# A change to a kernel

A Trainium2 kernel in Tile. Each change is traced through the code before it is run; then its result is given, and at the end why.

## The inputs

From the reference program:

~~~python
kernel_name = 'mk_adj_preln_d2_adj_1024_c7a37e'
def setup_inputs(seed: int = 0):
    np.random.seed(seed)
    _w = jnp.asarray
    def _rec_inputs():
        import jax
        import jax.numpy as jnp
        _gk = jax.random.key(seed)
        x = 7.22e-05 + 1 * jax.random.normal(jax.random.fold_in(_gk, 1), (2708, 1024), jnp.float32)
        _w = (1.0 + jnp.arange(2708, dtype=jnp.float32)) ** -0.5
        _w = _w / _w.mean()
        _pij = jnp.clip(0.0118168 * _w[:, None] * _w[None, :], 0.0, 1.0)
        _a = jax.random.uniform(jax.random.fold_in(_gk, 2), (2708, 2708)) < _pij
        adj = _a.astype(jnp.int32)
        return x, adj
    x, adj = _rec_inputs()
    def _L0_gnn_setup():
        import jax, jax.numpy as jnp
        import numpy as np
        N, D, O = (8192, 1024, 1024)
        key = jax.random.key(seed)
        ks = jax.random.split(key, 6)
        s = 1.0 / np.sqrt(D)
        x = jax.random.normal(ks[0], (N, D), dtype=jnp.float32)
        adj = jax.random.randint(ks[1], (N, N), 0, 2, dtype=jnp.int32)
        Wf = jax.random.normal(ks[2], (D, D), dtype=jnp.float32) * s
        Wg = jax.random.normal(ks[3], (D, D), dtype=jnp.float32) * s
        W = jax.random.normal(ks[4], (D, O), dtype=jnp.float32) * s
        bf = jnp.zeros((D,), dtype=jnp.float32)
        bg = jnp.zeros((D,), dtype=jnp.float32)
        bW = jnp.zeros((O,), dtype=jnp.float32)
        return {'x': x, 'adj': adj, 'Wf': Wf, 'bf': bf, 'Wg': Wg, 'bg': bg, 'W': W, 'bW': bW}
    _L0_gnn_all = _L0_gnn_setup()
    _L0_gnn_in = {k: v for k, v in _L0_gnn_all.items() if k in ('Wf', 'bf', 'Wg', 'bg', 'W', 'bW', )}
    del _L0_gnn_all
    def _L1_gnn_setup():
        import jax, jax.numpy as jnp
        import numpy as np
        N = 8192
        F_IN = 1024
        F_OUT = 1024
        ALPHA = 0.2
        NEG_INF = -9000000000000000.0
        key = jax.random.key(seed)
        k0, k1, k2, k3, k4 = jax.random.split(key, 5)
        input = jax.random.normal(k0, (N, F_IN), dtype=jnp.float32)
        W = jax.random.normal(k1, (F_IN, F_OUT), dtype=jnp.float32) * np.sqrt(2.0 / (F_IN + F_OUT)).astype(np.float32)
        a1 = jax.random.normal(k2, (F_OUT, 1), dtype=jnp.float32) * 0.05
        a2 = jax.random.normal(k3, (F_OUT, 1), dtype=jnp.float32) * 0.05
        adj = jax.random.randint(k4, (N, N), 0, 2, dtype=jnp.int32)
        return {'input': input, 'adj': adj, 'W': W, 'a1': a1, 'a2': a2}
    _L1_gnn_all = _L1_gnn_setup()
    _L1_gnn_in = {k: v for k, v in _L1_gnn_all.items() if k in ('W', 'a1', 'a2', )}
    del _L1_gnn_all
    return {
        "x": x,
        "adj": adj,
        "L0_gnn_Wf": _L0_gnn_in["Wf"],
        "L0_gnn_bf": _L0_gnn_in["bf"],
        "L0_gnn_Wg": _L0_gnn_in["Wg"],
        "L0_gnn_bg": _L0_gnn_in["bg"],
        "L0_gnn_W": _L0_gnn_in["W"],
        "L0_gnn_bW": _L0_gnn_in["bW"],
        "L1_gnn_W": _L1_gnn_in["W"],
        "L1_gnn_a1": _L1_gnn_in["a1"],
        "L1_gnn_a2": _L1_gnn_in["a2"],
    }
~~~

## The kernel

This version passes the check below. Lines that stand in the diff are not repeated here, as marked.

~~~python
from contextlib import ExitStack
import concourse.bass as bass
import concourse.tile as tile
from concourse import mybir
from concourse.masks import make_identity
from concourse._compat import with_exitstack
FP = mybir.dt.float32
BF = mybir.dt.bfloat16
I32 = mybir.dt.int32
AF = mybir.ActivationFunctionType
OP = mybir.AluOpType
AX = mybir.AxisListType
BIG = 2.0 ** 100
EPS = 1e-5
# ... lines 15 to 20 stand in the diff
    tc: tile.TileContext,
    x: bass.AP,
    adj: bass.AP,
    wf: bass.AP,
    bf: bass.AP,
    wg: bass.AP,
    bg: bass.AP,
    w0: bass.AP,
    bw: bass.AP,
    w1: bass.AP,
    a1: bass.AP,
    a2: bass.AP,
    out: bass.AP,
):
# ... lines 35 to 60 stand in the diff
    def slot(name, shape=(P, W), dt=FP):
        return slots.tile(list(shape), dt, tag="slot", name=name)
    def bank(name, shape=(P, W), dt=FP):
# ... lines 64 to 73 stand in the diff
    identb = consts.tile([P, P], BF, name="identb")
    nc.vector.tensor_copy(identb, ident)
    eps = consts.tile([P, 1], FP, name="eps")
    nc.vector.memset(eps, EPS)
    ones = consts.tile([P, 1], FP, name="ones")
    nc.vector.memset(ones, 1.0)
    flip = [0]
# ... lines 81 to 93 stand in the diff
        for cl in cols:
            n = cl.shape[0]
# ... lines 96 to 107 stand in the diff
            for k in range(NC):
                ps = bank("wT_ps")
                for i in range(4):
                    nc.tensor.transpose(ps[:, i * P:(i + 1) * P],
# ... lines 112 to 139 stand in the diff
            ps = bank("M_ps")
            for k in range(NC):
                nc.tensor.matmul(ps, wfT[k][a // 4][:, (a % 4) * P:(a % 4 + 1) * P], wgT[k][b],
# ... lines 143 to 148 stand in the diff
            nc.vector.bn_stats(st[:n, i], xt[:n, i * (D // 2):(i + 1) * (D // 2)])
        mv = stats.tile([P, 2], FP, name="mv")
        nc.vector.bn_aggr(mv[:n], st[:n].rearrange("p a b -> p (a b)"))
        rs = stats.tile([P, 1], FP, name="rs")
        nc.scalar.activation(rs[:n], mv[:n, 1:2], AF.Sqrt, bias=eps[:n])
# ... lines 154 to 163 stand in the diff
            ht = row("h")
            if n < P:
# ... lines 166 to 179 stand in the diff
            ps = bank("h_ps")
            o = 0
            for ht, (_, n) in zip(hts, panels[p]):
                nc.tensor.transpose(ps[:, o:o + n], ht[:n, c * P:(c + 1) * P], ident[:n, :n])
# ... lines 184 to 202 stand in the diff
            for s in range(0, N, 2 * W):
                cw = min(2 * W, N - s)
                a = rows_.tile([P, 2 * W], I32, tag="row", name="adj_i")
                nc.sync.dma_start(a[:n, :cw], adj[r0:r0 + n, s:s + cw])
                m = slot("nm", (P, 2 * W), BF)
# ... lines 208 to 240 stand in the diff
        m = stats.tile([P, 4], FP, name="mcol")
        nc.vector.memset(m, 0.0)
        o = 0
        for i, (_, n) in enumerate(panels[p]):
            nc.tensor.transpose(ps[:n, i * P:i * P + P], acc[:, o:o + n], ident)
            nc.vector.tensor_reduce(m[:n, i:i + 1], ps[:n, i * P:i * P + P], AX.X, OP.max)
            o += n
        return m
    def column_sum_inverse(p, acc):
        ps = bank("sum_ps")
        r = stats.tile([P, 4], FP, name="rcol")
        o = 0
        for i, (_, n) in enumerate(panels[p]):
            nc.tensor.matmul(ps[:n, i:i + 1], acc[:, o:o + n], ones, start=True, stop=True)
# ... lines 255 to 397 stand in the diff
    def take_softmax(p):
        got["sm"] = softmax(p, got["S"], got["m"])
    def take_sums(p, sm):
# ... lines 401 to 428 stand in the diff
        w = width[p]
# ... lines 430 to 476 stand in the diff
def kernel(**inputs):
    import numpy as _np
    import concourse.bacc as _bacc
    import concourse.tile as _tile
    from concourse import mybir as _mybir
    from concourse.bass_utils import run_bass_kernel_spmd as _run
    nc = _bacc.Bacc("TRN2", target_bir_lowering=False, num_devices=1)
    arrays, args = {}, []
    for name in _INS:
        a = _np.ascontiguousarray(inputs[name])
        arrays[f"in_{name}_dram"] = a
        args.append(nc.dram_tensor(f"in_{name}_dram", a.shape, _mybir.dt.from_np(a.dtype), kind="ExternalInput").ap())
    for i, (shape, dtype) in enumerate(_OUTS):
        dt = _mybir.dt.from_np(_np.dtype(dtype))
        args.append(nc.dram_tensor(f"out_{i}_dram", shape, dt, kind="ExternalOutput").ap())
    with _tile.TileContext(nc) as tc:
        kernel_body(tc, *args)
    r = _run(nc, [arrays], core_ids=[0])
    got = tuple(r.results[0][f"out_{i}_dram"] for i in range(len(_OUTS)))
    return got[0]
~~~

## The check

Each version is built for the chip and then run in the instruction-level simulator with its race detector on. The run must end, and the outputs must be finite and agree with the reference within bounds. A version can fail by a data race, a semaphore race, a deadlock, NaN or inf, wrong values, a read of memory that it has not written, or a refusal by the build. The simulator fills memory that was never written with NaN and refuses most reads of bytes that still belong to an earlier tile. Tile gives a tile its slot at its first write; tiles of one tag take their slots in the order in which the code first writes them, while other ready work may be reordered; a deadlock over slots is found when the kernel is built. The race detector takes semaphore waits and drains, with what follows from them, as order. Queue order serves between TensorE's matmuls and transposes, except in the row-tile case below; on another engine it does not order a compute instruction's write after an earlier compute instruction's read, whatever the distance. It also counts as data races, when nothing orders them, two engines on one PSUM bank and 32-partition quadrant, reads included; two matmuls from different row tiles of one tiling mode into one bank and quadrant; and two Pool instructions in which different Q7 cores both read or both write the same 16 partitions, the cores being counted from each operand's start partition. A wait on an engine's compute instruction covers its earlier compute instructions. Most reads of SBUF or PSUM bytes last written under another tensor's name are refused, padding included.

## Change 1, to the kernel above

~~~diff
--- before.py
+++ after.py
@@ -15,6 +15,8 @@
 ALPHA = 0.2
 P = 128
 W = 512
+H = W // 2
+M1, M2, M3, M5, M6, M7, M4 = range(7)
 @with_exitstack
 def kernel_body(
     ctx: ExitStack,
@@ -35,26 +37,41 @@
     nc = tc.nc
     N, D = x.shape
     NC = D // P
-    tiles, panels = [], []
-    left = list(range(0, N, W))
-    n_full = (N // (2 * W)) * 2
-    for p in range(n_full):
-        panels.append([(p * W + i * P, P) for i in range(W // P)])
-    rest, at = N - n_full * W, n_full * W
-    halves = [rest - rest // 2, rest // 2] if rest > W else [rest] if rest else []
-    for hw in halves:
-        panels.append([(at + o, min(P, hw - o)) for o in range(0, hw, P)])
-        at += hw
-    for pt in panels:
-        tiles += pt
+    NH = NC // 2
+    NP = -(-N // W)
+    NP += NP % 2
+    left, panels, at = N, [], 0
+    full = (N - 1) // (2 * W) if N % (2 * W) else N // (2 * W)
+    widths = [W] * (2 * full)
+    rest = N - sum(widths)
+    if rest:
+        assert rest % 2 == 0
+        widths += [rest // 2] * 2
+    for w in widths:
+        assert w % 2 == 0
+        panels.append([(at + o, min(P, w - o)) for o in range(0, w, P)])
+        at += w
+    tiles = [t for q in panels for t in q]
     NT, NP = len(tiles), len(panels)
     first = [sum(len(q) for q in panels[:p]) for p in range(NP)]
-    col0 = [pt[0][0] for pt in panels]
-    width = [sum(n for _, n in pt) for pt in panels]
+    width = widths
+    pair_panels = []
+    p = 0
+    while p < NP:
+        if p + 3 < NP and widths[p] == widths[p + 3]:
+            pair_panels += [(p, p + 2), (p + 1, p + 3)]
+            p += 4
+        else:
+            pair_panels.append((p, p + 1))
+            p += 2
+    pairs = [(first[a] + i, first[b] + i) for a, b in pair_panels for i in range(len(panels[a]))]
+    NQ = len(pairs)
+    pair_of = {t: (q, k) for q, ts in enumerate(pairs) for k, t in enumerate(ts)}
+    rows_of = [tiles[a][1] for a, _ in pairs]
     consts = ctx.enter_context(tc.tile_pool(name="consts", bufs=1))
-    slots = ctx.enter_context(tc.tile_pool(name="slots", bufs=74))
+    slots = ctx.enter_context(tc.tile_pool(name="slots", bufs=82))
     strm = ctx.enter_context(tc.tile_pool(name="strm", bufs=3))
-    rows_ = ctx.enter_context(tc.tile_pool(name="rows", bufs=6))
+    rows_ = ctx.enter_context(tc.tile_pool(name="rows", bufs=5))
     stats = ctx.enter_context(tc.tile_pool(name="stats", bufs=4))
     psum = ctx.enter_context(tc.tile_pool(name="psum", bufs=8, space=bass.MemoryType.PSUM))
     dram = ctx.enter_context(tc.tile_pool(name="dram", bufs=1, space=bass.MemoryType.DRAM))
@@ -64,10 +81,11 @@
         return psum.tile(list(shape), dt, tag="bank", name=name)
     def row(name):
         return rows_.tile([P, D], FP, tag="row", name=name)
-    hT_d = [dram.tile([P, NC, P], FP, name=f"hT_d{t}") for t in range(NT)]
-    q_d = [dram.tile([P, NC, W], FP, name=f"q_d{p}") for p in range(NP)]
-    h_d = [dram.tile([P, NC, NT, P], FP, name=f"h{l}_d") for l in range(2)]
-    mk_d = [dram.tile([P, NT, W], BF, name=f"mk_d{p}") for p in range(NP)]
+    hs_d = [dram.tile([P, 7, len(panels[a]), NH, P], FP, name=f"hs_d{i}") for i, (a, _) in enumerate(pair_panels)]
+    q_d = [dram.tile([P, 7, NH, H], FP, name=f"q_d{p}") for p in range(NP)]
+    hg_d = [dram.tile([P, 7, NH, NQ, P], FP, name=f"hg{l}_d") for l in range(2)]
+    h_d = [[dram.tile([P, D], FP, name=f"h{l}_d{t}") for t in range(NT)] for l in range(2)]
+    mk_d = [dram.tile([P, NQ, 2, W], BF, name=f"mk_d{p}") for p in range(NP)]
     x1_d = [dram.tile([P, D], FP, name=f"x1_d{t}") for t in range(NT)]
     ident = consts.tile([P, P], FP, name="ident")
     make_identity(nc, ident)
@@ -81,13 +99,30 @@
     def copy(o, i):
         flip[0] ^= 1
         (nc.vector.tensor_copy if flip[0] else nc.scalar.copy)(o, i)
+    later, credit = [], [0.0]
+    def behind(us):
+        credit[0] = min(credit[0] + us, 2 * us)
+        while later and credit[0] > 0:
+            cost, go = later.pop(0)
+            credit[0] -= cost
+            go()
+    def flush():
+        while later:
+            later.pop(0)[1]()
     def row_to_all(v, name):
         t = row(name)
         nc.sync.dma_start(t, bass.AP(tensor=v.tensor, offset=v.offset, ap=[[0, P], [1, D]]))
         return t
-    def dot(o, a, b):
-        junk = row("junk")
-        nc.vector.scalar_tensor_tensor(junk[:o.shape[0]], a, 1.0, b, op0=OP.mult, op1=OP.mult, accum_out=o)
+    def dot2(o, ws, b):
+        n = o.shape[0]
+        part = stats.tile([P, 2], FP, name="part")
+        for e in range(2):
+            junk = slot("junk")
+            nc.vector.scalar_tensor_tensor(junk[:n], ws[e], 1.0, b[e], op0=OP.mult, op1=OP.mult,
+                                           accum_out=part[:n, e:e + 1])
+        nc.vector.tensor_add(o, part[:n, 0:1], part[:n, 1:2])
+    def halves(t, n=P):
+        return [t[:n, e * W:(e + 1) * W] for e in range(2)]
     def spread(o, cols):
         ps = bank("sp_ps")
         w = 0
@@ -96,12 +131,12 @@
             nc.tensor.transpose(ps[:, w:w + n], cl.to_broadcast([n, P]), ident[:n, :n])
             w += n
         copy(o, ps[:, :w])
+    def sub(o, a, b):
+        nc.vector.tensor_tensor(o, a, b, OP.subtract)
     def load_half(w, c, e, name):
         t = slot(name)
         nc.sync.dma_start(t, w[c * P:(c + 1) * P, e * W:(e + 1) * W])
         return t
-    def load_rows(w, name):
-        return [[load_half(w, c, e, f"{name}{c}_{e}") for e in range(2)] for c in range(NC)]
     def transposed(ws, name):
         res = [[slot(f"{name}T{k}_{a}") for a in range(2)] for k in range(NC)]
         for a in range(2):
@@ -112,28 +147,19 @@
                                         ws[4 * a + i][k // 4][:, (k % 4) * P:(k % 4 + 1) * P], ident)
                 copy(res[k][a], ps)
         return res
+    wf_s = [[load_half(wf, c, e, f"wf{c}_{e}") for e in range(2)] for c in range(NC)]
     bfb, bgb = row_to_all(bf, "bfb"), row_to_all(bg, "bgb")
-    wf_s = load_rows(wf, "wf")
-    wg_s = load_rows(wg, "wg")
-    def dot2(o, ws, b):
-        part = stats.tile([P, 2], FP, name="part")
-        for e in range(2):
-            junk = slot("junk2")
-            nc.vector.scalar_tensor_tensor(junk, ws[e], 1.0, b[:, e * W:(e + 1) * W], op0=OP.mult, op1=OP.mult,
-                                           accum_out=part[:, e:e + 1])
-        nc.vector.tensor_add(o, part[:, 0:1], part[:, 1:2])
+    wg_s = [[load_half(wg, c, e, f"wg{c}_{e}") for e in range(2)] for c in range(NC)]
     u = consts.tile([P, NC], FP, name="u")
     v = consts.tile([P, NC], FP, name="v")
+    c0 = consts.tile([P, 1], FP, name="c0")
     wfT = transposed(wf_s, "wf")
     wgT = transposed(wg_s, "wg")
     for c in range(NC):
-        dot2(u[:, c:c + 1], wg_s[c], bfb)
-        dot2(v[:, c:c + 1], wf_s[c], bgb)
-    c0 = consts.tile([P, 1], FP, name="c0")
-    dot(c0, bfb, bgb)
-    vb = [slot(f"vb{g}") for g in range(2)]
-    for g in range(2):
-        spread(vb[g], [v[:, 4 * g + i:4 * g + i + 1] for i in range(4)])
+        dot2(v[:, c:c + 1], wf_s[c], halves(bgb))
+    for c in range(NC):
+        dot2(u[:, c:c + 1], wg_s[c], halves(bfb))
+    dot2(c0, halves(bfb), halves(bgb))
     M = [[None, None] for _ in range(NC)]
     for a in range(NC):
         for b in range(2):
@@ -143,6 +169,9 @@
                                  start=(k == 0), stop=(k == NC - 1))
             M[a][b] = slot(f"M{a}_{b}")
             copy(M[a][b], ps)
+    vb = [slot(f"vb{g}") for g in range(2)]
+    for g in range(2):
+        spread(vb[g], [v[:, 4 * g + i:4 * g + i + 1] for i in range(4)])
     def normalize(ht, xt, n):
         st = stats.tile([P, 2, 6], FP, name="bn")
         for i in range(2):
@@ -154,10 +183,26 @@
         nc.vector.reciprocal(rs[:n], rs[:n])
         nc.vector.tensor_scalar(ht[:n], xt[:n], mv[:n, 0:1], rs[:n], op0=OP.subtract, op1=OP.mult)
         nc.vector.tensor_scalar(ht[:n], ht[:n], 0.0, None, op0=OP.max)
-    def store_h(l, t, ht, n):
-        nc.gpsimd.dma_start(h_d[l][:, :, t, :], ht.rearrange("p (c q) -> p c q", q=P))
-    nr = consts.tile([P, NT], FP, name="nr")
-    for p in range(NP):
+    def left_sums(a11, a12, a21, a22):
+        s = [slot(f"ls{i}") for i in range(4)]
+        s1, s2, s3, s4 = (t[:, :a11.shape[1]] for t in s)
+        nc.vector.tensor_add(s1, a21, a22)
+        sub(s2, s1, a11)
+        sub(s3, a11, a21)
+        sub(s4, a12, s2)
+        return {M1: a11, M2: a12, M3: s4, M4: a22, M5: s1, M6: s2, M7: s3}
+    def pair_h(l, t, hb):
+        q, k = pair_of[t]
+        if not k:
+            nc.gpsimd.dma_start(h_d[l][t], hb)
+            return
+        ha = row("ha")
+        nc.sync.dma_start(ha, h_d[l][pairs[q][0]])
+        ls = left_sums(ha[:, :W], hb[:, :W], ha[:, W:], hb[:, W:])
+        for m, s in ls.items():
+            nc.gpsimd.dma_start(hg_d[l][:, m, :, q, :], s.rearrange("p (c d) -> p c d", d=P))
+    r_ = consts.tile([P, NT], FP, name="r")
+    def transposed_h(p):
         hts = []
         for i, (r0, n) in enumerate(panels[p]):
             t = first[p] + i
@@ -166,14 +211,9 @@
                 nc.vector.memset(ht, 0.0)
             nc.sync.dma_start(ht[:n], x[r0:r0 + n, :])
             normalize(ht, ht, n)
-            store_h(0, t, ht, n)
-            part = stats.tile([P, 2], FP, name="part")
-            for e in range(2):
-                junk = slot("junk2")
-                nc.vector.scalar_tensor_tensor(junk[:n], ht[:n, e * W:(e + 1) * W], 1.0, vb[e][:n], op0=OP.mult,
-                                               op1=OP.mult, accum_out=part[:n, e:e + 1])
-            nc.vector.tensor_add(nr[:n, t:t + 1], part[:n, 0:1], part[:n, 1:2])
-            nc.vector.tensor_scalar(nr[:n, t:t + 1], nr[:n, t:t + 1], c0[:n], -1.0, op0=OP.add, op1=OP.mult)
+            dot2(r_[:n, t:t + 1], halves(ht, n), [vb[e][:n] for e in range(2)])
+            nc.vector.tensor_add(r_[:n, t:t + 1], r_[:n, t:t + 1], c0[:n])
+            pair_h(0, t, ht)
             hts.append(ht)
         hp = []
         for c in range(NC):
@@ -184,19 +224,41 @@
                 o += n
             hp.append(slot(f"hp{c}"))
             copy(hp[c][:, :o], ps[:, :o])
-            o = 0
-            for i, (_, n) in enumerate(panels[p]):
-                nc.gpsimd.dma_start(hT_d[first[p] + i][:, c, :n], hp[c][:, o:o + n])
-                o += n
+        return hp
+    def pair_hT(i, ha, hb):
+        a, w = pair_panels[i][0], width[pair_panels[i][0]]
+        nt, part = w // P, w % P
+        for c in range(NH):
+            ls = left_sums(ha[c][:, :w], ha[c + NH][:, :w], hb[c][:, :w], hb[c + NH][:, :w])
+            for m, s in ls.items():
+                nc.gpsimd.dma_start(hs_d[i][:, m, :nt, c, :], s[:, :nt * P].rearrange("p (t j) -> p t j", j=P))
+                if part:
+                    nc.gpsimd.dma_start(hs_d[i][:, m, nt, c, :part], s[:, nt * P:])
+    def project_q(p, hp):
         w = width[p]
+        h = w // 2
+        qs = []
         for b in range(NC):
             ps = bank("q_ps")
             for k in range(NC):
                 nc.tensor.matmul(ps[:, :w], M[k][b // 4][:, (b % 4) * P:(b % 4 + 1) * P], hp[k][:, :w],
                                  start=(k == 0), stop=(k == NC - 1))
-            qt = slot("q_ev")
-            nc.scalar.activation(qt[:, :w], ps[:, :w], AF.Identity, bias=u[:, b:b + 1])
-            nc.gpsimd.dma_start(q_d[p][:, b, :w], qt[:, :w])
+            qs.append(slot(f"q{b}"))
+            nc.scalar.activation(qs[b][:, :w], ps[:, :w], AF.Identity, bias=u[:, b:b + 1])
+        for c in range(NH):
+            lo, hi = qs[c], qs[c + NH]
+            t12, t34 = slot("t12"), slot("t34")
+            sub(t12[:, :h], lo[:, h:w], lo[:, :h])
+            sub(t12[:, h:w], hi[:, h:w], t12[:, :h])
+            sub(t34[:, :h], hi[:, h:w], lo[:, h:w])
+            sub(t34[:, h:w], hi[:, :h], t12[:, h:w])
+            two = lambda t: t[:, :w].rearrange("p (k i) -> p k i", k=2)
+            nc.gpsimd.dma_start(q_d[p][:, M1, c, :h], lo[:, :h])
+            nc.gpsimd.dma_start(q_d[p][:, M2:M3 + 1, c, :h], two(hi))
+            nc.gpsimd.dma_start(q_d[p][:, M5:M6 + 1, c, :h], two(t12))
+            nc.gpsimd.dma_start(q_d[p][:, M7:M4 + 1, c, :h], two(t34))
+    def transposed_mask(p):
+        w = width[p]
         nm = []
         for r0, n in panels[p]:
             pieces = []
@@ -208,33 +270,23 @@
                 nc.vector.tensor_scalar(m[:n, :cw], a[:n, :cw], 0.0, -BIG, op0=OP.is_le, op1=OP.mult)
                 pieces.append(m)
             nm.append(pieces)
-        for t0 in range(0, NT, 2):
+        for q in range(NQ):
             ps = bank("mk_ps", (P, 2, W), BF)
             mt = slot("mk_ev", (P, 2, W), BF)
-            for k in range(2):
-                j0, nj = tiles[t0 + k]
+            for k, t in enumerate(pairs[q]):
+                j0, nj = tiles[t]
                 s, c = divmod(j0, 2 * W)
                 o = 0
                 for i, (_, n) in enumerate(panels[p]):
                     nc.tensor.transpose(ps[:nj, k, o:o + n], nm[i][s][:n, c:c + nj], identb[:n, :n])
                     o += n
-            if tiles[t0][1] == P and tiles[t0 + 1][1] == P:
-                copy(mt[:, :, :w], ps[:, :, :w])
-                nc.gpsimd.dma_start(mk_d[p][:, t0:t0 + 2, :w], mt[:, :, :w])
-            else:
-                for k in range(2):
-                    nj = tiles[t0 + k][1]
-                    copy(mt[:nj, k, :w], ps[:nj, k, :w])
-                    nc.gpsimd.dma_start(mk_d[p][:nj, t0 + k, :w], mt[:nj, k, :w])
-    def load_mask(p, t0):
+            n = rows_of[q]
+            copy(mt[:n, :, :w], ps[:n, :, :w])
+            nc.gpsimd.dma_start(mk_d[p][:n, q, :, :w], mt[:n, :, :w])
+    def load_mask(p, q):
         mt = slot("mask", (P, 2, W), BF)
-        w = width[p]
-        if tiles[t0][1] == P and tiles[t0 + 1][1] == P:
-            nc.sync.dma_start(mt[:, :, :w], mk_d[p][:, t0:t0 + 2, :w])
-        else:
-            for k in range(2):
-                nj = tiles[t0 + k][1]
-                nc.sync.dma_start(mt[:nj, k, :w], mk_d[p][:nj, t0 + k, :w])
+        w, n = width[p], rows_of[q]
+        nc.sync.dma_start(mt[:n, :, :w], mk_d[p][:n, q, :, :w])
         return mt
     def column_max(p, acc):
         ps = bank("mx_ps")
@@ -255,143 +307,225 @@
             nc.vector.reciprocal(r[:n, i:i + 1], ps[:n, i:i + 1])
             o += n
         return r
-    def add_up(sm, t, Pt, w):
-        n, k = tiles[t][1], t % 2
-        if t in (2, 3):
-            nc.vector.tensor_add(sm[k][:, :w], Pt[t - 2][:, :w], Pt[t][:, :w])
-        elif t > 3:
-            nc.vector.tensor_add(sm[k][:n, :w], sm[k][:n, :w], Pt[t][:n, :w])
-    def aggregate(l, p, Pt, then={}):
-        w, G = width[p], NT // 2
-        gT = []
-        for c in range(NC):
-            ps = bank("g_ps")
-            for t0 in range(0, NT, G):
-                hc = strm.tile([P, G, P], FP, tag="hc", name="hc")
-                nc.sync.dma_start(hc, h_d[l][:, c, t0:t0 + G, :])
-                for t in range(t0, t0 + G):
-                    n = tiles[t][1]
-                    nc.tensor.matmul(ps[:, :w], hc[:n, t - t0, :], Pt[t][:n, :w],
-                                     start=(t == 0), stop=(t == NT - 1))
-            g = slot(f"gT{c}")
-            copy(g[:, :w], ps[:, :w])
-            gT.append(g)
-            if c in then:
-                then[c]()
+    def weights_ready(p, q, S, sm, T1):
+        w, n = width[p], rows_of[q]
+        h = w // 2
+        a, b = (S[t] for t in pairs[q])
+        if q == 0:
+            nc.vector.tensor_copy(sm[0][:, :w], a[:, :w])
+            nc.vector.tensor_copy(sm[1][:, :w], b[:, :w])
+        else:
+            nc.vector.tensor_add(sm[0][:n, :w], sm[0][:n, :w], a[:n, :w])
+            nc.vector.tensor_add(sm[1][:n, :w], sm[1][:n, :w], b[:n, :w])
+        if q == NQ - 1:
+            nc.vector.tensor_add(sm[0][:, :w], sm[0][:, :w], sm[1][:, :w])
+        if q % 2 == 0:
+            T1.append(slot("T1"))
+        sub(T1[q // 2][:n, (q % 2) * H:(q % 2) * H + h], a[:n, h:w], a[:n, :h])
+        sub(a[:n, h:w], b[:n, h:w], a[:n, h:w])
+    def aggregate(l, p, S, T1, then={}):
+        w = width[p]
+        h = w // 2
+        gT = [slot(f"gT{c}") for c in range(NC)]
+        lo, hi = slice(0, h), slice(h, w)
+        def right(m, q):
+            n = rows_of[q]
+            a, b = (S[t] for t in pairs[q])
+            return {M1: a[:n, lo], M2: b[:n, lo], M3: b[:n, hi], M5: T1[q // 2][:n, (q % 2) * H:(q % 2) * H + h],
+                    M6: a[:n, lo], M7: a[:n, hi], M4: b[:n, lo]}[m]
+        def product(m, acc, start, evict):
+            for d in range(NH):
+                hc = strm.tile([P, NQ, P], FP, tag="hc", name="hc")
+                nc.sync.dma_start(hc, hg_d[l][:, m, d])
+                for q in range(NQ):
+                    nc.tensor.matmul(acc[d][:, :h], hc[:rows_of[q], q, :], right(m, q), start=(start and q == 0),
+                                     stop=(q == NQ - 1), skip_group_check=True)
+                evict(d)
+                behind(3.0)
+            if m in then:
+                then[m]()
+        m1 = [slot(f"m1_{i}") for i in range(2)]
+        m15 = [slot(f"m15_{i}") for i in range(2)]
+        u2 = [slot(f"u2_{i}") for i in range(2)]
+        part = lambda t, d: t[d // 2][:, (d % 2) * H:(d % 2) * H + h]
+        X, Y = [[bank(f"g{k}{d}") for d in range(NH)] for k in "xy"]
+        product(M1, X, True, lambda d: nc.scalar.copy(part(m1, d), X[d][:, :h]))
+        for q in range(NQ):
+            n = rows_of[q]
+            a, b = (S[t] for t in pairs[q])
+            sub(a[:n, lo], b[:n, hi], right(M5, q))
+        product(M5, Y, True, lambda d: nc.vector.tensor_add(part(m15, d), Y[d][:, :h], part(m1, d)))
+        product(M2, X, False, lambda d: nc.scalar.copy(gT[d][:, lo], X[d][:, :h]))
+        for q in range(NQ):
+            n = rows_of[q]
+            a, b = (S[t] for t in pairs[q])
+            sub(b[:n, lo], b[:n, lo], a[:n, lo])
+        Z = [bank(f"gz{d}") for d in range(NH)]
+        product(M6, Z, True, lambda d: nc.vector.tensor_add(part(u2, d), Z[d][:, :h], part(m1, d)))
+        product(M3, Y, False, lambda d: nc.vector.tensor_add(gT[d][:, hi], Y[d][:, :h], part(u2, d)))
+        product(M7, Z, False, lambda d: nc.vector.tensor_add(gT[d + NH][:, hi], Z[d][:, :h], part(m15, d)))
+        product(M4, Z, False, lambda d: nc.vector.tensor_add(gT[d + NH][:, lo], Z[d][:, :h], part(m1, d)))
         return gT
-    def project(p, gT, w_d, name, finish):
-        ws = load_rows(w_d, name)
-        o = 0
-        for i, (_, n) in enumerate(panels[p]):
-            pss = []
-            for e in range(2):
-                ps = bank("o_ps")
-                for c in range(NC):
-                    nc.tensor.matmul(ps[:n], gT[c][:, o:o + n], ws[c][e], start=(c == 0), stop=(c == NC - 1))
-                pss.append(ps)
-            finish(first[p] + i, i, pss)
-            o += n
+    def project(p, gT, w_d, name, finish, by_tile):
+        ws = [None, None]
+        nt = len(panels[p])
+        at = [sum(n for _, n in panels[p][:i]) for i in range(nt)]
+        order = [(i, e) for i in range(nt) for e in range(2)] if by_tile else [(i, e) for e in range(2) for i in range(nt)]
+        for i, e in order:
+            n = panels[p][i][1]
+            if ws[e] is None:
+                ws[e] = [load_half(w_d, c, e, name) for c in range(NC)]
+            ps = bank("o_ps")
+            for c in range(NC):
+                nc.tensor.matmul(ps[:n], gT[c][:, at[i]:at[i] + n], ws[e][c], start=(c == 0), stop=(c == NC - 1))
+            finish(first[p] + i, i, e, ps)
+            behind(4.0)
     bwb = [slot(f"bwb{e}") for e in range(2)]
     wab = [[slot(f"wab{k}_{e}") for e in range(2)] for k in range(2)]
-    for e in range(2):
-        nc.sync.dma_start(bwb[e], bass.AP(tensor=bw.tensor, offset=bw.offset + e * W, ap=[[0, P], [1, W]]))
     wa = consts.tile([P, 2, NC], FP, name="wa")
+    f = [consts.tile([P, NT], FP, name=f"f{k}") for k in range(2)]
+    f2s = consts.tile([P, NT], FP, name="f2s")
+    for k in range(2):
+        nc.vector.memset(f[k], 0.0)
     def prepare_layer1():
+        for e in range(2):
+            nc.sync.dma_start(bwb[e], bass.AP(tensor=bw.tensor, offset=bw.offset + e * W, ap=[[0, P], [1, W]]))
         ab = [row_to_all(a, f"ab{k}") for k, a in enumerate((a1, a2))]
         for c in range(NC):
             ws = [load_half(w1, c, e, "w1a") for e in range(2)]
             for k in range(2):
-                dot2(wa[:, k, c:c + 1], ws, ab[k])
+                dot2(wa[:, k, c:c + 1], ws, halves(ab[k]))
+    def prepare_layer1_too():
         for k in range(2):
             for e in range(2):
                 spread(wab[k][e], [wa[:, k, 4 * e + i:4 * e + i + 1] for i in range(4)])
-    f = [consts.tile([P, NT], FP, name=f"f{k}") for k in range(2)]
-    for k in range(2):
-        nc.vector.memset(f[k], 0.0)
-    f2s = consts.tile([P, NT], FP, name="f2s")
     def scores(p):
         w = width[p]
-        q = []
-        for b in range(NC):
-            qt = slot(f"q{b}")
-            nc.sync.dma_start(qt[:, :w], q_d[p][:, b, :w])
-            q.append(qt)
-        nrb = slot("nrb")
-        spread(nrb[:, :w], [nr[:n, first[p] + i:first[p] + i + 1] for i, (_, n) in enumerate(panels[p])])
-        acc = slot("acc")
-        S = []
-        for t in range(NT):
-            n = tiles[t][1]
-            if t % 2 == 0:
-                mk = load_mask(p, t)
-            hT = strm.tile([P, NC, P], FP, tag="hT", name="hT")
-            nc.sync.dma_start(hT[:, :, :n], hT_d[t][:, :, :n])
-            ps = bank("s_ps")
-            for k in range(NC):
-                nc.tensor.matmul(ps[:n, :w], hT[:, k, :n], q[k][:, :w], start=(k == 0), stop=(k == NC - 1))
-            s = slot(f"S{t}")
-            nc.vector.tensor_tensor(s[:n, :w], ps[:n, :w], nrb[:n, :w], OP.max)
-            nc.vector.tensor_tensor(s[:n, :w], s[:n, :w], mk[:n, t % 2, :w], OP.add)
-            S.append(s)
-            if t == 1:
-                nc.vector.tensor_tensor(acc[:, :w], S[0][:, :w], S[1][:, :w], OP.max)
-            elif t > 1:
-                nc.vector.tensor_tensor(acc[:n, :w], acc[:n, :w], s[:n, :w], OP.max)
-        return S, acc
+        h = w // 2
+        lo, hi = slice(0, h), slice(h, w)
+        B = [[slot(f"qb{m}_{g}", (P, 2, H)) for g in range(NH // 2)] for m in range(7)]
+        for m in (M1, M6, M5, M7, M2, M4, M3):
+            for g in range(NH // 2):
+                nc.sync.dma_start(B[m][g][:, :, :h], q_d[p][:, m, 2 * g:2 * g + 2, :h])
+        rb = slot("rb")
+        spread(rb[:, :w], [r_[:n, first[p] + i:first[p] + i + 1] for i, (_, n) in enumerate(panels[p])])
+        acc = [slot(f"acc{k}") for k in range(2)]
+        S = [None] * NT
+        for q in range(NQ):
+            n = rows_of[q]
+            i, j = next((i, pairs[q][0] - first[a]) for i, (a, _) in enumerate(pair_panels)
+                        if first[a] <= pairs[q][0] < first[a] + len(panels[a]))
+            mk = load_mask(p, q)
+            sa, sb = slot("Sa"), slot("Sb")
+            S[pairs[q][0]], S[pairs[q][1]] = sa, sb
+            def product(m, ps, start):
+                A = slot("As", (P, NH, P))
+                nc.sync.dma_start(A[:, :, :n], hs_d[i][:, m, j, :, :n])
+                for k in range(NH):
+                    nc.tensor.matmul(ps[:n, :h], A[:, k, :n], B[m][k // 2][:, k % 2, :h], start=(start and k == 0),
+                                     stop=(k == NH - 1), skip_group_check=True)
+            X, Y, Z = (bank(f"s{k}") for k in "xyz")
+            m1, t = slot("sm1"), slot("st")
+            product(M1, X, True)
+            for s in (lo, hi):
+                nc.vector.tensor_add(m1[:n, s], X[:n, :h], rb[:n, s])
+            product(M6, Z, True)
+            nc.vector.tensor_add(t[:n, lo], Z[:n, :h], m1[:n, hi])
+            product(M5, Y, True)
+            nc.vector.tensor_add(t[:n, hi], Y[:n, :h], m1[:n, hi])
+            product(M7, Z, False)
+            nc.vector.tensor_add(sb[:n, hi], Z[:n, :h], t[:n, hi])
+            product(M2, X, False)
+            nc.vector.tensor_add(sa[:n, lo], X[:n, :h], rb[:n, lo])
+            product(M4, Z, False)
+            nc.vector.tensor_add(sb[:n, lo], Z[:n, :h], m1[:n, lo])
+            product(M3, Y, False)
+            nc.vector.tensor_add(sa[:n, hi], Y[:n, :h], t[:n, lo])
+            for k, s in enumerate((sa, sb)):
+                nc.vector.scalar_tensor_tensor(s[:n, :w], s[:n, :w], 0.0, mk[:n, k, :w], op0=OP.max, op1=OP.add)
+            for k, s in enumerate((sa, sb)):
+                if q == 0:
+                    nc.vector.tensor_copy(acc[k][:, :w], s[:, :w])
+                else:
+                    nc.vector.tensor_tensor(acc[k][:n, :w], acc[k][:n, :w], s[:n, :w], OP.max)
+            behind(4.0)
+        nc.vector.tensor_tensor(acc[0][:, :w], acc[0][:, :w], acc[1][:, :w], OP.max)
+        return S, acc[0]
     def softmax(p, S, m):
         w = width[p]
         mb = slot("mb")
         spread(mb[:, :w], [m[:n, i:i + 1] for i, (_, n) in enumerate(panels[p])])
-        sm = [slot(f"sm{k}") for k in range(2)]
-        for t in range(NT):
-            n = tiles[t][1]
-            nc.vector.tensor_tensor(S[t][:n, :w], S[t][:n, :w], mb[:n, :w], OP.subtract)
-            nc.scalar.activation(S[t][:n, :w], S[t][:n, :w], AF.Exp)
-            if t >= 2:
-                add_up(sm, t - 2, S, w)
-        for t in (NT - 2, NT - 1):
-            add_up(sm, t, S, w)
-        nc.vector.tensor_add(sm[0][:, :w], sm[0][:, :w], sm[1][:, :w])
-        return sm[0]
+        sm, T1 = [slot(f"sm{k}") for k in range(2)], []
+        def exps(q):
+            n = rows_of[q]
+            for t in pairs[q]:
+                sub(S[t][:n, :w], S[t][:n, :w], mb[:n, :w])
+                nc.scalar.activation(S[t][:n, :w], S[t][:n, :w], AF.Exp)
+        def step(q):
+            def go():
+                if q < NQ:
+                    exps(q)
+                if q:
+                    weights_ready(p, q - 1, S, sm, T1)
+            return go
+        for q in range(NQ + 1):
+            later.append((3.5, step(q)))
+        return sm[0], T1
     mx = [None] * NP
-    def running_max(t0):
-        for p in range(NP):
-            mk = load_mask(p, t0)
-            w = width[p]
-            for t in (t0, t0 + 1):
-                n = tiles[t][1]
-                if t == 0:
-                    mx[p] = slot(f"mx{p}")
-                    nc.vector.tensor_scalar(mx[p][:, :w], mk[:, 0, :w], f[1][:, 0:1], None, op0=OP.add)
-                else:
-                    nc.vector.scalar_tensor_tensor(mx[p][:n, :w], mk[:n, t % 2, :w], f[1][:n, t:t + 1], mx[p][:n, :w],
-                                                   op0=OP.add, op1=OP.max)
+    def running_max(q):
+        def step(p):
+            def go():
+                mk = load_mask(p, q)
+                w, n = width[p], rows_of[q]
+                for k, t in enumerate(pairs[q]):
+                    if q == 0 and k == 0:
+                        mx[p] = slot(f"mx{p}")
+                        nc.vector.tensor_scalar(mx[p][:, :w], mk[:, 0, :w], f[1][:, t:t + 1], None, op0=OP.add)
+                    else:
+                        nc.vector.scalar_tensor_tensor(mx[p][:n, :w], mk[:n, k, :w], f[1][:n, t:t + 1], mx[p][:n, :w],
+                                                       op0=OP.add, op1=OP.max)
+            return go
+        return [(1.3, step(p)) for p in range(NP)]
     def finish0(r):
-        def go(t, i, pss):
+        xs = {}
+        def go(t, i, e, ps):
             r0, n = tiles[t]
-            xt = row("x_res")
-            nc.sync.dma_start(xt[:n], x[r0:r0 + n, :])
-            for e in range(2):
-                xe = xt[:n, e * W:(e + 1) * W]
-                nc.gpsimd.tensor_add(xe, xe, bwb[e][:n])
-                nc.vector.scalar_tensor_tensor(xe, pss[e][:n], r[:n, i:i + 1], xe, op0=OP.mult, op1=OP.add)
+            if t not in xs:
+                xs[t] = row("x_res")
+                nc.sync.dma_start(xs[t][:n], x[r0:r0 + n, :])
+                for k in range(2):
+                    nc.gpsimd.tensor_add(xs[t][:n, k * W:(k + 1) * W], xs[t][:n, k * W:(k + 1) * W], bwb[k][:n])
+            xt = xs[t]
+            xe = xt[:n, e * W:(e + 1) * W]
+            nc.vector.scalar_tensor_tensor(xe, ps[:n], r[:n, i:i + 1], xe, op0=OP.mult, op1=OP.add)
+            if e == 0:
+                return
             nc.gpsimd.dma_start(x1_d[t][:n], xt[:n])
-            hn = row("hn")
-            if n < P:
-                nc.vector.memset(hn, 0.0)
-            normalize(hn, xt, n)
-            store_h(1, t, hn, n)
-            for k in range(2):
-                part = stats.tile([P, 2], FP, name="part")
-                for e in range(2):
-                    junk = slot("junk2")
-                    nc.vector.scalar_tensor_tensor(junk[:n], hn[:n, e * W:(e + 1) * W], 1.0, wab[k][e][:n], op0=OP.mult,
-                                                   op1=OP.mult, accum_out=part[:n, e:e + 1])
-                nc.vector.tensor_add(f[k][:n, t:t + 1], part[:n, 0:1], part[:n, 1:2])
-            nc.vector.tensor_scalar(f2s[:n, t:t + 1], f[1][:n, t:t + 1], ALPHA, None, op0=OP.mult)
-            if t % 2:
-                running_max(t - 1)
+            def norm():
+                if n < P:
+                    nc.vector.memset(xt, 0.0) if False else None
+                normalize(xt, xt, n)
+            def dots():
+                for k in range(2):
+                    dot2(f[k][:n, t:t + 1], halves(xt, n), [wab[k][e][:n] for e in range(2)])
+                nc.vector.tensor_scalar(f2s[:n, t:t + 1], f[1][:n, t:t + 1], ALPHA, None, op0=OP.mult)
+            later.append((3.5, norm))
+            later.append((3.0, dots))
+            later.append((2.6, lambda: pair_h(1, t, xt)))
+            q, k = pair_of[t]
+            if k:
+                later.extend(running_max(q))
         return go
+    hps = {}
+    last = pair_panels[-1]
+    for i, (a, b) in enumerate(pair_panels):
+        hps[a], hps[b] = transposed_h(a), transposed_h(b)
+        pair_hT(i, hps[a], hps[b])
+        if (a, b) != last:
+            for p in (a, b):
+                project_q(p, hps.pop(p))
+            for p in (a, b):
+                transposed_mask(p)
     got = {}
     def take_max(p):
         got["m"] = column_max(p, got["acc"])
@@ -401,28 +535,39 @@
         got["r"] = column_sum_inverse(p, sm)
     got["S"], got["acc"] = scores(0)
     take_max(0)
-    take_softmax(0)
+    for p in last:
+        project_q(p, hps.pop(p))
+        if p == last[0]:
+            take_softmax(0)
+            flush()
+    for p in last:
+        transposed_mask(p)
     prepare_layer1()
     for p in range(NP):
-        Pt, sm, then = got["S"], got["sm"], {}
+        S, (sm, T1), then = got["S"], got["sm"], {}
         if p + 1 < NP:
             got["S"], got["acc"] = scores(p + 1)
-            then = {0: lambda p=p: take_max(p + 1), 1: lambda p=p: take_softmax(p + 1)}
-        then[NC - 2] = lambda p=p, sm=sm: take_sums(p, sm)
-        gT = aggregate(0, p, Pt, then)
-        project(p, gT, w0, "w0_", finish0(got["r"]))
+        if p == 0:
+            prepare_layer1_too()
+        flush()
+        if p + 1 < NP:
+            then = {M5: lambda p=p: take_max(p + 1), M2: lambda p=p: take_softmax(p + 1)}
+        then[M7] = lambda p=p, sm=sm: take_sums(p, sm)
+        gT = aggregate(0, p, S, T1, then)
+        project(p, gT, w0, "w0_", finish0(got["r"]), p == NP - 1)
+    flush()
     def shifts1(p):
         k, t0 = len(panels[p]), first[p]
-        M1 = column_max(p, mx[p])[:, :k]
+        top = column_max(p, mx[p])[:, :k]
         f1 = f[0][:, t0:t0 + k]
         z, m, c = (stats.tile([P, 4], FP, name=nm)[:, :k] for nm in ("z", "m1", "none"))
-        nc.vector.tensor_add(z, f1, M1)
+        nc.vector.tensor_add(z, f1, top)
         nc.vector.scalar_tensor_tensor(m, z, ALPHA, z, op0=OP.mult, op1=OP.max)
-        nc.vector.tensor_scalar(c, M1, -BIG / 2, None, op0=OP.is_ge)
+        nc.vector.tensor_scalar(c, top, -BIG / 2, None, op0=OP.is_ge)
         nc.vector.tensor_mul(m, m, c)
-        nc.vector.tensor_scalar(c, M1, -BIG / 2, -BIG, op0=OP.is_lt, op1=OP.mult)
+        nc.vector.tensor_scalar(c, top, -BIG / 2, -BIG, op0=OP.is_lt, op1=OP.mult)
         nc.vector.tensor_add(m, m, c)
-        nc.vector.tensor_sub(z, f1, m)
+        sub(z, f1, m)
         nc.vector.scalar_tensor_tensor(m, f1, ALPHA, m, op0=OP.mult, op1=OP.subtract)
         return z, m
     def weights1(p, z, m):
@@ -430,47 +575,54 @@
         ub, vb1 = slot("ub"), slot("vb1")
         spread(ub[:, :w], [z[:n, i:i + 1] for i, (_, n) in enumerate(panels[p])])
         spread(vb1[:, :w], [m[:n, i:i + 1] for i, (_, n) in enumerate(panels[p])])
-        sm = [slot(f"sm{k}") for k in range(2)]
-        Pt = []
-        for t in range(NT):
-            n = tiles[t][1]
-            if t % 2 == 0:
-                mk = load_mask(p, t)
-            y, s = slot("y"), slot(f"P{t}")
-            nc.vector.tensor_scalar(y[:n, :w], vb1[:n, :w], f2s[:n, t:t + 1], None, op0=OP.add)
-            nc.vector.scalar_tensor_tensor(s[:n, :w], ub[:n, :w], f[1][:n, t:t + 1], y[:n, :w], op0=OP.add, op1=OP.max)
-            nc.vector.tensor_tensor(s[:n, :w], s[:n, :w], mk[:n, t % 2, :w], OP.add)
-            nc.scalar.activation(s[:n, :w], s[:n, :w], AF.Exp)
-            Pt.append(s)
-            if t >= 2:
-                add_up(sm, t - 2, Pt, w)
-        for t in (NT - 2, NT - 1):
-            add_up(sm, t, Pt, w)
-        nc.vector.tensor_add(sm[0][:, :w], sm[0][:, :w], sm[1][:, :w])
-        return Pt, sm[0]
+        sm, T1, S = [slot(f"sm{k}") for k in range(2)], [], [None] * NT
+        def exps(q):
+            n = rows_of[q]
+            mk = load_mask(p, q)
+            for k, t in enumerate(pairs[q]):
+                y, s = slot("y"), slot("P")
+                S[t] = s
+                nc.vector.tensor_scalar(y[:n, :w], vb1[:n, :w], f2s[:n, t:t + 1], None, op0=OP.add)
+                nc.vector.scalar_tensor_tensor(s[:n, :w], ub[:n, :w], f[1][:n, t:t + 1], y[:n, :w], op0=OP.add, op1=OP.max)
+                nc.vector.tensor_tensor(s[:n, :w], s[:n, :w], mk[:n, k, :w], OP.add)
+                nc.scalar.activation(s[:n, :w], s[:n, :w], AF.Exp)
+        def step(q):
+            def go():
+                if q < NQ:
+                    exps(q)
+                if q:
+                    weights_ready(p, q - 1, S, sm, T1)
+            return go
+        for q in range(NQ + 1):
+            later.append((5.5, step(q)))
+        return S, sm[0], T1
     def finish1(r):
-        def go(t, i, pss):
+        os = {}
+        def go(t, i, e, ps):
             r0, n = tiles[t]
-            xt, o = row("x1_res"), row("o")
-            nc.sync.dma_start(xt[:n], x1_d[t][:n])
-            for e in range(2):
-                nc.scalar.activation(o[:n, e * W:(e + 1) * W], pss[e][:n], AF.Relu, scale=r[:n, i:i + 1])
-            nc.vector.tensor_add(o[:n], o[:n], xt[:n])
-            nc.gpsimd.dma_start(out[r0:r0 + n, :], o[:n])
+            if t not in os:
+                os[t] = row("o"), row("x1_res")
+                nc.sync.dma_start(os[t][1][:n], x1_d[t][:n])
+            o, xt = (a[:n, e * W:(e + 1) * W] for a in os[t])
+            nc.scalar.activation(o, ps[:n], AF.Relu, scale=r[:n, i:i + 1])
+            nc.vector.tensor_add(o, o, xt)
+            nc.gpsimd.dma_start(out[r0:r0 + n, e * W:(e + 1) * W], o)
         return go
     def take_shifts(p):
         got["zm"] = shifts1(p)
     def take_weights(p):
-        got["P"], got["sm"] = weights1(p, *got["zm"])
+        got["P"] = weights1(p, *got["zm"])
     take_shifts(0)
     take_weights(0)
+    flush()
     for p in range(NP):
-        Pt, sm, then = got["P"], got["sm"], {}
+        (S, sm, T1), then = got["P"], {}
         if p + 1 < NP:
-            then = {0: lambda p=p: take_shifts(p + 1), 1: lambda p=p: take_weights(p + 1)}
-        then[NC - 2] = lambda p=p, sm=sm: take_sums(p, sm)
-        gT = aggregate(1, p, Pt, then)
-        project(p, gT, w1, "w1_", finish1(got["r"]))
+            then = {M1: lambda p=p: take_shifts(p + 1), M5: lambda p=p: take_weights(p + 1)}
+        then[M7] = lambda p=p, sm=sm: take_sums(p, sm)
+        gT = aggregate(1, p, S, T1, then)
+        project(p, gT, w1, "w1_", finish1(got["r"]), True)
+        flush()
 _INS = ["x", "adj", "L0_gnn_Wf", "L0_gnn_bf", "L0_gnn_Wg", "L0_gnn_bg", "L0_gnn_W", "L0_gnn_bW",
         "L1_gnn_W", "L1_gnn_a1", "L1_gnn_a2"]
 _OUTS = [((2708, 1024), "float32")]
~~~

### Trace

1. Hunks in diff order.
 - Constants `H=256` and `M1..M4` as indices 0..6.
 - Panel widths and pair lists; pool `slots` 74 to 82, `rows` 6 to 5.
 - DRAM tiles `hs_d`, `q_d`, `hg_d`, `h_d`, `mk_d` reshaped.
 - `later`/`behind`/`flush` queue; `dot2`, `sub`; `vb` moved after `M`.
 - `left_sums`, `pair_h`, `transposed_h`, `pair_hT`, `project_q`: tag `slot`, DRAM.
 - Masks per pair `q`.
 - `weights_ready`, and `aggregate` with X, Y, Z of four banks each; `project` ordered by tile or by half.
 - `scores` with seven products; `softmax`, `running_max`, `finish0` deferred.
 - Driver loops; layer 1 `weights1`, `finish1`, and `then` keyed by product.

2. Geometry. N=2708, so `full` = 2707//1024 = 2 and `widths` = [512]*4+[330]*2. NT=16+6=22. `pair_panels` = (0,2),(1,3),(4,5), NQ=11. Pairs begin (0,8) and end (18,21); `rows_of` is 128 ten times, then 74. Mask pieces start at 0, 1024 and 2048; panel 5's last tile spans 2634..2708, inside the piece 2048..2708. The indices fit.

3. SBUF bytes per partition: slots 82*2048=167936; `hc` 3*11*512=16896; rows 5*4096=20480; consts about 512+256+5*32+96+64+192+96=1376; stats about 4*(64+8*32)=1280. The sum is 207968 against about 208 KiB. Space suffices.

4. Do the seven products compute the right block? The right factors for `q` after `project_q` are M1 lo[:h], M2/M3 the two halves of hi, M5/M6 from t12 and M7/M4 from t34. With b11, b12, b21, b22 these are M5 = b12-b11, M6 = b22-b12+b11, M7 = b22-b12, and M4 = b21-t12[h:w] = b21-b22+b12-b11. On the left are s1=a21+a22, s2=s1-a11, s3=a11-a21 and s4=a12-s2. This is the Winograd scheme; U2=M1+M6, and M2, M3 and M4 combine with the signs used. Values close.

5. PSUM accumulation across products: X takes M1 with start at q=0, is copied, then M2 with start False adds. The Trainium skill's PSUM page says a matmul without the first flag adds where the bit is set, and that a synchronised mid-group read is allowed. Closed.

6. Slots in `scores(4)`, which runs while `S` of panel 3 waits. Live: S 22, T1 6, sm 1, wab 4, bwb 2, mx 6, B 14, rb 1, acc 2 = 58. At q=9 the new S tiles reach 20, giving 78; mask, `sm1`, `st` and one `As` give 82. At q=10 the B tiles of M1, M6, M5 and M7 see their last use before `sa` is written, freeing 8. It fits exactly.

7. Slots in layer-0 `aggregate`: S(p) 22, S(p+1) 22, sm 1, fixed 12, m1/m15/u2 6, gT 8, mb 1, new sm 2, new T1 6 = 80, as T1(p) ends with M5. Fits.

8. Banks in layer 0. `X, Y = [[bank(f"g{k}{d}") ...` makes eight tiles on a tag with `bufs=8`. After M5, X0..3 and Y0..3 hold all eight. `then = {M5: ... take_max(p + 1)` then asks for `mx_ps`. Does it block? X0 leaves with M2's `nc.scalar.copy(gT[d][:, lo], X[d][:, :h])`. That first write of `gT[0]` is on tag `slot`; `column_max` writes only a stats tile and a bank. M2's matmuls open no bank. So M2 can go ahead, X0 is freed, and `mx_ps` follows. `take_softmax`, whose `mb` is a slot, stands after M2, with X gone. No cycle here.

9. Banks in layer 1. The dictionary is `then = {M1: ... take_shifts(p + 1), M5: ... take_weights(p + 1)}`. At p=0, after M1 only X holds banks, so `mx_ps` gets one and returns it to Y. After M5, X0..3 and Y0..3 fill all eight: X must survive to M2, Y to M3. `weights1` now runs `spread(ub[:, :w], ...)`: its transposes open `sp_ps`, a ninth bank, and `copy(o, ps[:, :w])` is the first write of `ub`, tag `slot`.

10. Can X0 be released first, as in step 8? Its last reader is the M2 copy to `gT[0]`. `gT[0]` got its handle at the top, but its first write is this copy, standing after the first writes of `ub` and `vb1`. First writes on tag `slot` keep code order, so `gT[0]` waits for `ub`; `ub` waits for the transposes into `sp_ps`; `sp_ps` waits for a bank; the earliest bank, X0, waits for the `gT[0]` copy. Y is released later still, after M3. Other ready work, such as the M2 matmuls or the `sub` calls, frees no bank. The cycle is closed, and free slots do not help, since order rather than count blocks `gT[0]`.

11. Could an older holder give a bank? `o_ps`, `sum_ps` and `mx_ps` precede, and their readers are not blocked, but once they return their banks X and Y occupy all eight; Y3 was itself written before `sp_ps` in order. No spare exists.

12. Rows of the short tiles. `finish0` loads `xs[t][:n]` with n=74 for tile 18, and `nc.vector.memset(xt, 0.0) if False else None` does nothing. `pair_h(1, t, xt)` then runs `nc.gpsimd.dma_start(h_d[l][t], hb)` over 128 partitions. Rows 74..127 of this `x_res` tile have no writer. Layer 0 has its `memset(ht, 0.0)`, the layer-1 path none. A refused read would follow in the simulator.

13. Masks: `mk_d[p][:n, q]` is written and loaded with the same n and w. `hs_d` columns `:part` match `A[:, :, :n]`. `finish0`'s Pool adds touch SBUF only. Each closes.

14. Two faults stand. The slot cycle of steps 9 and 10 is met while the kernel is built, on any schedule that keeps first-write order. The unwritten rows of step 12 need a run, which the build does not reach. The forecast is a deadlock found at build, with the unwritten read behind it.

Verdict before the run: it deadlocks (chance of passing: 3 in 100).

### Result

The version deadlocked.

~~~text
DeadlockException: Deadlock detected!
Tile sp_ps_13745 (needed by I-13746, InstMatmult from kernel.py::131) is waiting for a slot of tag 'bank' of pool 'psum' (bufs=8); all of that tag's slots are held by gx0_13590, gx1_13591, gx2_13592, gx3_13593, gy0_13594, gy1_13595, gy2_13596, gy3_13597.
Tile hc_13960 (needed by I-13961, InstDMACopy from kernel.py::339) is waiting for a slot of tag 'hc' (without tag= or offset=, a tile's tag is its name) of pool 'strm' (bufs=3); all of that tag's slots are held by hc_13881, hc_13914, hc_13928.
If the tiles on a line above must be live at the same time, raise bufs= for their tag or give some of them another tag.
  line 644, in kernel: with _tile.TileContext(nc) as tc:
~~~

## Trying a fix

Steps 9 and 10: sp_ps_13745 is the transpose bank for `ub`, its holders gx0_13590 to gy3_13597 are X and Y, and hc_13960 waits downstream. A repair must write `gT[0]` before `ub`. Step 12's unwritten rows need their memset restored before the load.

~~~diff
--- before.py
+++ after.py
@@ -493,4 +493,6 @@
             if t not in xs:
                 xs[t] = row("x_res")
+                if n < P:
+                    nc.vector.memset(xs[t], 0.0)
                 nc.sync.dma_start(xs[t][:n], x[r0:r0 + n, :])
                 for k in range(2):
@@ -503,6 +505,4 @@
             nc.gpsimd.dma_start(x1_d[t][:n], xt[:n])
             def norm():
-                if n < P:
-                    nc.vector.memset(xt, 0.0) if False else None
                 normalize(xt, xt, n)
             def dots():
@@ -619,5 +619,5 @@
         (S, sm, T1), then = got["P"], {}
         if p + 1 < NP:
-            then = {M1: lambda p=p: take_shifts(p + 1), M5: lambda p=p: take_weights(p + 1)}
+            then = {M1: lambda p=p: take_shifts(p + 1), M2: lambda p=p: take_weights(p + 1)}
         then[M7] = lambda p=p, sm=sm: take_sums(p, sm)
         gT = aggregate(1, p, S, T1, then)
~~~

After M2 the four `gT` copies precede `ub` and release X, so both `sp_ps` tiles and then Z find banks. Layer 1 peaks near 78 of 82 slots: two weight sets 44, `gT` 8, partial products 6, `T1` 6, `mx` 6 and a few others. The memset covers rows 74 to 127 before the DMA and adds no tile. The remaining risk is a fault that the failed build hid. Chance of passing: 80 in 100.

The patched version passed the check.

The patched version passes, which confirms that `take_weights` after M2 lets the build finish; it was not run on a chip. The patch cures the fault and gives up queueing the next weights before M2's products. "A repair must write `gT[0]` before `ub`" is false: called after M1, the spreads would find four banks free of X. The sum behind "Layer 1 peaks near 78 of 82 slots" is too high. The last two `P` tiles of the next panel are first written after M4, when the current panel's `a` tiles, last read in M7, are already released, so the two weight sets never hold 44 slots together. `mx[0]` and `mx[1]` have had their last reader by then too. The peak stays within 82 all the same. No run tested the memset alone, so its need is not proven by a run.

## Why change 1 failed

The deciding rule is Tile's: tiles of one tag are first written in code order, whatever slots are free. Here the copy that would free a bank first writes `gT[0]`, which shares tag `slot` with `ub`. Before the change, `aggregate` accumulated one `g_ps` at a time, so its callbacks at 0 and 1 found spare banks.

On a chip. The build stops while the instructions are being ordered, so no program exists and nothing reaches a chip.

The trace in hindsight. The forecast was right, by the real cause. Steps 9 and 10 decided it, and step 11 rightly found no spare bank. Step 8's clearance of layer 0 is borne out: its M5 and M2 callbacks stay as they were in the patched version, which builds and passes. The space sum in step 3 recounts to 207968, and steps 6 and 7 recount to 82 and 80 slots.

The failing version was never run as far as step 12's second fault, rows 74..127 of `x_res` without a writer. The patched version zeroes each short tile before its load, so those rows are written there.

To carry over. When a change keeps accumulators open in every PSUM bank across several products, check each callback placed between them for a new bank, and check whether the copy that would free a bank first writes a tile whose tag the callback also first writes earlier in code order.
